# Selective state-space block with convolution, gating, layer norms and bitwise stage

A Trainium2 kernel in raw Bass, and a series of changes to it. Each change is traced through the code, then its result is given.

The kernel runs 48 tiles of 384 tokens, six to an image, with 16 state steps per tile; images 1 to 6 go through a hardware loop on each engine. The vector engine forms `uhg` (the pool engine does so for one step in four) and scans it, the scalar engine makes the decay `a`, the pool engine weighs the result, and the tensor engine sums it into `ps_y`. Between the steps of one tile, the queues carry normalisation, projections and convolution for following tiles, and gating, output projection, second layer norm and the `ffn` stages for earlier ones. The sync engine moves inputs, regrouped states, residuals and outputs by DMA. Counting semaphores such as `g_used`, `out_done`, `res_added` and `ln2_var` order the engines, and PSUM banks are shared between uses under those counts.

## The inputs

The reference program's inputs, by name, type and shape:

~~~text
x: float32 [8, 48, 48, 256]
L0_conv_W_in: float32 [256, 1024]
L0_conv_conv_k: float32 [3, 3, 1, 512]
L0_conv_W_xproj: float32 [512, 40]
L0_conv_W_dt: float32 [8, 512]
L0_conv_b_dt: float32 [512]
L0_conv_A_log: float32 [16]
L0_conv_Dskip: float32 [512]
L0_conv_W_dtN: float32 [512, 16]
L0_conv_b_dtN: float32 [16]
L0_conv_ln_g: float32 [512]
L0_conv_ln_b: float32 [512]
L0_conv_W_out: float32 [512, 256]
L0_conv_b_out: float32 [256]
~~~

## The kernel

This version passes the check below. Parts that the changes do not touch are left out, as marked.

~~~python
from contextlib import ExitStack
import concourse.bass as bass
from concourse import mybir
F32 = mybir.dt.float32
I32 = mybir.dt.int32
ALU = mybir.AluOpType
ACT = mybir.ActivationFunctionType
AX_X = mybir.AxisListType.X
P = 128
IMAGES, SIDE, DM = 8, 48, 256
DI, NS, DTR = 512, 16, 8
NC = DI // P
KM = DM // P
ROWS = 8
TOK = ROWS * SIDE
KT = TOK // P
TPB = SIDE // ROWS
TILES = IMAGES * TPB
BLOCKS = DI // 32
POOL_Q = 3
QS = 4
NG = 4
STEPS = NG * QS
RING = 4
XH_TILES = 3
XLN_TILES = 3
SEM_DMA = 16
B_ROW, C_ROW = 32, 64
XP_ROWS = 96
class Tile:
    def __init__(self, b, s):
        self.b, self.s = b, s
        self.idx = b * TPB + s
        self.half = b * (TPB // 2) + s // 2
    def at(self, n):
        return Tile(self.b, self.s + n)
    def exists(self):
        return not isinstance(self.b, int) or 0 <= self.idx < TILES
    def after(self, n):
        return not isinstance(self.b, int) or self.idx >= n
    def first_of_image(self):
        return self.s % TPB == 0
    def last_of_image(self):
        return self.s % TPB == TPB - 1
# ... lines 45 to 63 left out
def build(nc, x, W_in, conv_k, W_xproj, W_dt, b_dt, A_log, Dskip, W_dtN, b_dtN, ln_g, ln_b, W_out, b_out, out):
    x_tiles = x.rearrange("b (s r) w m -> (b s) (r w) m", r=ROWS).rearrange("i (k p) m -> i p k m", p=P)
    out_tiles = out.rearrange("b (s r) w m -> (b s) (r w) m", r=ROWS).rearrange("i (k p) m -> i p k m", p=P)
    with ExitStack() as ctx:
        def sb(name, shape, dt=F32):
            return ctx.enter_context(nc.sbuf_tensor(name, shape, dt))
        def pb(name):
            return ctx.enter_context(nc.psum_tensor(name, [P, 512], F32))
        def sem(name):
            return ctx.enter_context(nc.semaphore(name))
        win = sb("win", [P, KM, 2 * DI])
        wout = sb("wout", [P, NC, DM])
        wxp = sb("wxp", [P, NG, XP_ROWS])
        wdt = sb("wdt", [DTR + 1, DI])
        wdtn = sb("wdtn", [P, NG, B_ROW + NS])
        taps = sb("taps", [P, 3, BLOCKS])
        conv_w = sb("conv_w", [P, 3, BLOCKS, 32])
        ident = sb("ident", [P, P])
        mean_w = sb("mean_w", [P, P])
        nsum = sb("nsum", [P, 32])
# ... lines 84 to 86 left out
        bdtn = sb("bdtn", [P, 1])
        gam = sb("gam", [P, NG])
        bet = sb("bet", [P, NG])
        a4 = sb("a4", [P, QS])
        bout = sb("bout", [1, DM])
        ones_row = sb("ones_row", [1, P])
        one_c = sb("one_c", [P, 1])
        eps1 = sb("eps1", [P, 1])
        eps2 = sb("eps2", [P, 1])
        one_nc = sb("one_nc", [P, NC])
        idx16 = sb("idx16", [P, 16])
        score16 = sb("score16", [P, 16])
        xin = sb("xin", [P, KT, DM])
        st1 = sb("st1", [P, KT, 6])
        wait_pad1 = sb("wait_pad1", [P, 1])
        wait_pad2 = sb("wait_pad2", [P, 1])
        mv1 = sb("mv1", [P, KT, 2])
        rs1 = sb("rs1", [P, KT])
        xlnT = sb("xlnT", [P, XLN_TILES, KM, TOK])
# ... lines 106 to 148 left out
        bounce = nc.dram_tensor("bounce", [2, 2, NS, TOK], F32, kind="Internal").ap()
# ... lines 150 to 216 left out
        WEIGHT_DMAS = 3 + 4 * 3 + NG + 1 + NC + 2 + 2 * 4 + 3
        block = ctx.enter_context(nc.Block())
        @block.sync
        def _(sp):
            def load(dst, src):
                sp.dma_start(dst, src, allow_slow_non_contiguous=True).then_inc(weights_in, SEM_DMA)
            def load_weights():
                for y in range(3):
# ... lines 225 to 262 left out
            def load_x(t):
                if t.after(1):
                    sp.wait_ge(xt_done, t.idx * KM)
                sp.dma_start(xin[:], x_tiles[t.idx]).then_inc(xin_loaded, SEM_DMA)
# ... lines 267 to 284 left out
            def load_states(t):
# ... lines 286 to 288 left out
                if t.after(2):
                    sp.wait_ge(u_ready, t.at(-1).idx * STEPS)
                    sp.wait_ge(pool_u_ready, t.at(-1).idx * STEPS)
                    sp.wait_ge(g_ready, t.at(-1).idx * STEPS)
                    full = t.half * (4 * SEM_DMA)
                    sp.wait_ge(db4_loaded[par], full)
# ... lines 295 to 304 left out
            def load_residual(t):
                if t.after(1):
                    sp.wait_ge(out_stored, t.idx * SEM_DMA)
                sp.dma_start(res[:], x_tiles[t.idx]).then_inc(res_loaded, SEM_DMA)
            def store(t):
                sp.wait_ge(final_ready, t.idx + 1)
                sp.dma_start(out_tiles[t.idx], res[:]).then_inc(out_stored, SEM_DMA)
            def body(b):
                for s in range(TPB):
                    i = Tile(b, s)
                    load_group(i, 1)
                    if i.at(3).exists():
                        load_x(i.at(3))
                    if i.at(1).exists():
                        for g in range(NG):
                            load_stack(i.at(1), g)
                    load_group(i, 2)
                    load_group(i, 3)
                    if i.at(-2).exists():
                        store(i.at(-2))
                    if i.at(-1).exists():
                        load_residual(i.at(-1))
                    if i.at(1).exists():
                        load_group(i.at(1), 0)
                        load_states(i.at(1))
# ... lines 330 to 349 left out
        def _(pe):
            def transpose_x(t, ps_free):
                pe.wait_ge(xln_ready, t.idx + 1)
                for m in range(KM):
                    ps_free(m)
                    for k in range(KT):
                        mm = pe.transpose(ps_c[m][:, k * P:(k + 1) * P], xin[:, k, m * P:(m + 1) * P], ident[:])
                    mm.then_inc(xt_done, 1)
# ... lines 358 to 366 left out
            def conv(t, g, newest):
# ... lines 368 to 372 left out
                for dx in range(3):
                    for c in range(NC):
                        mm = pe.matmul(ps_c[g % 2][32 * c:32 * c + 32, 0:TOK], conv_w[:, dx, NG * c + g, :],
                                       xh4[:, g % 2, c, :, dx:dx + SIDE], start=dx == 0, stop=dx == 2,
                                       skip_group_check=True)
                mm.then_inc(conv_done, 1)
            def x_project(t):
                pe.wait_ge(xc_ready, t.idx * NG + NG)
                if t.after(2):
                    pe.wait_ge(centred, t.idx - 1)
                for g in range(NG):
                    mm = pe.matmul(ps_w[0][0:XP_ROWS, 0:TOK], wxp[:, g, :], xc[:, t.s % 2, g, :],
                                   start=g == 0, stop=g == NG - 1)
                mm.then_inc(xproj_done, 1)
            def dt_project(t):
                pe.wait_ge(xp_ready, t.idx + 1)
                if t.after(1):
                    pe.wait_ge(db_ready, t.idx)
                if t.after(3):
                    pe.wait_ge(res_added, t.idx * KT - 2 * KT)
                for g in range(NG):
                    pe.matmul(ps_dt[g][:, 0:TOK], wdt[:, g * P:(g + 1) * P], xp[0:DTR + 1, :],
                              start=True, stop=True).then_inc(dtp_done, 1)
            def dtn_project(t):
                pe.wait_ge(dt_ready, t.idx * NG + NG)
                for g in range(NG):
                    mm = pe.matmul(ps_d[0][0:B_ROW + NS, 0:TOK], wdtn[:, g, :], dt[:, g, :],
                                   start=g == 0, stop=g == NG - 1)
                mm.then_inc(dtn_done, 1)
            def sum_states(i, st):
                g, q = st // QS, st % QS
                bank = ps_y[g % 2]
                if q == 0:
# ... lines 406 to 408 left out
                    for c in range(NC):
                        mm = pe.matmul(bank[32 * c:32 * c + 32, 0:TOK], skip_w[:, g, c, :], x4[:, g % 2, c, :],
                                       start=True, stop=False, skip_group_check=True)
                    mm.then_inc(skip_added, QS)
                pe.wait_ge(g_ready, i.idx * STEPS + st + 1)
                for c in range(NC):
                    mm = pe.matmul(bank[32 * c:32 * c + 32, 0:TOK], nsum[:], uhg[:, st % RING, c, :],
                                   start=False, stop=q == QS - 1, skip_group_check=True)
                mm.then_inc(g_used, 1)
            def y_mean(t):
                pe.wait_ge(y_ready, t.idx * NG + NG)
                pe.wait_ge(sz_ready, t.idx * NG + NG)
                if t.after(1):
                    pe.wait_ge(res_added, t.idx * KT - KT + 2)
                for g in range(NG):
                    mm = pe.matmul(ps_w[0][:, 0:TOK], mean_w[:], y[:, t.s % 2, g, :], start=g == 0, stop=g == NG - 1)
                mm.then_inc(mean_done, 1)
            def y_var(t, lo, hi):
                if lo == 0:
                    pe.wait_ge(sz_ready, t.idx * NG + 3)
                    if t.after(1):
                        pe.wait_ge(res_added, t.idx * KT - KT + 1)
                for g in range(lo, hi):
                    pe.wait_ge(squared, t.idx * NG + g + 1)
                    pe.matmul(ps_w[1][:, 0:TOK], mean_w[:], sq[:, g, :],
                              start=g == 0, stop=g == NG - 1).then_inc(sq_used, 1)
            def z_project(t, g):
                bank = ps_w[1 - g % 2]
                if g == 0:
                    pe.wait_ge(xlnT_ready, t.idx * KM + KM)
                    if t.after(1):
                        pe.wait_ge(rstd_ready, t.idx)
                elif g == 1:
                    if t.at(1).exists():
                        pe.wait_ge(xp_ready, t.idx + 2)
                    if t.after(1):
# ... lines 445 to 451 left out
            def out_project(t, k):
                nxt = t.at(1)
                if k == 0:
                    pe.wait_ge(gated, t.idx * NG + NG)
                    pe.wait_ge(rstd_ready, t.idx + 1)
                    if nxt.exists():
                        pe.wait_ge(sz_ready, nxt.idx * NG + 3)
                elif k == 1:
                    pe.wait_ge(centred, t.idx + 1)
                    if nxt.exists():
                        pe.wait_ge(sz_ready, nxt.idx * NG + 4)
                else:
                    if t.after(1):
                        pe.wait_ge(res_added, t.idx * KT)
                    if nxt.at(1).exists():
                        pe.wait_ge(dt_ready, nxt.idx * NG + NG + 2)
                for g in range(NG):
                    pe.matmul(ps_out[k][:, 0:DM], y[:, t.s % 2, g, k * P:(k + 1) * P], wout[:, g, :],
                              start=g == 0, stop=False)
                pe.matmul(ps_out[k][:, 0:DM], ones_row[:], bout[:], start=False, stop=True).then_inc(out_done, 1)
            def body(b):
                for s in range(TPB):
                    i = Tile(b, s)
                    prev, nxt, ahead = i.at(-1), i.at(1), i.at(3)
                    for st in range(STEPS):
                        if nxt.exists():
                            if st == 7:
                                x_project(nxt)
                            if st == 8:
                                dt_project(nxt)
                        if st == 10:
                            z_project(i, 0)
                            z_project(i, 1)
                        if prev.exists() and st == 14:
                            out_project(prev, 0)
                            out_project(prev, 1)
                        if ahead.exists() and st == 15:
                            project(ahead, 2)
                            project(ahead, 3)
                        if st >= 2:
                            sum_states(i, st - 2)
                        elif prev.exists():
                            sum_states(prev, st + STEPS - 2)
                        if nxt.exists():
                            if 1 <= st <= NG:
                                conv(nxt, st - 1, nxt.at(1) if nxt.at(1).exists() else nxt)
                            if st == 12:
                                dtn_project(nxt)
                        if ahead.exists() and st == 12:
                            transpose_x(ahead, lambda m: pe.wait_ge(dt_ready, nxt.idx * NG + 3 + m))
                        if st == 11:
                            z_project(i, 2)
                            z_project(i, 3)
                        if prev.exists():
                            if st == 2:
                                y_mean(prev)
                            if st == 5:
                                y_var(prev, 0, NG)
                            if st == 14:
                                out_project(prev, 2)
                        if ahead.exists() and st == 13:
                            project(ahead, 0)
                            project(ahead, 1)
            def start_tile(t, ps_free):
                transpose_x(t, ps_free)
                for c in range(NC):
                    project(t, c)
# ... lines 519 to 535 left out
            body(IMAGES - 1)
            last = Tile(IMAGES - 1, TPB - 1)
            sum_states(last, STEPS - 2)
            sum_states(last, STEPS - 1)
            y_mean(last)
            y_var(last, 0, NG)
            for k in range(KT):
                out_project(last, k)
        @block.scalar
        def _(act):
            def decay(i, st):
                g, q = st // QS, st % QS
                if q == 0:
                    act.wait_ge(dt4_loaded[g % 2], i.idx * (8 * SEM_DMA) + (g // 2 + 1) * 4 * SEM_DMA)
                if i.after(1) or st > 1:
                    act.wait_ge(h_ready, i.idx * STEPS + st - 1)
                act.activation(a[:, st % 2], dt4[:, g % 2], ACT.Exp, scale=a4[:, q:q + 1]).then_inc(a_ready, 1)
            def ln1_log_var(t):
                act.wait_ge(ln1_var, t.idx + 1)
                if t.after(1):
                    act.wait_ge(xln_ready, t.idx)
                act.activation(rs1[:], mv1[:, :, 1], ACT.Ln, bias=eps1[:]).then_inc(ln1_log, 1)
            def ln1_scale(t):
                act.wait_ge(ln1_log, t.idx + 1)
                act.activation(rs1[:], rs1[:], ACT.Exp, scale=-0.5).then_inc(ln1_rstd, 1)
            def ln2_scale(t):
                act.wait_ge(ln2_var, t.idx + 1)
                if t.after(1):
                    act.wait_ge(final_ready, t.idx)
                act.activation(rs2[:], mv2[:, :, 1], ACT.Ln, bias=eps2[:]).then_inc(ln2_log, 1)
                act.wait_ge(ln2_log, t.idx + 1)
                act.activation(rs2[:], rs2[:], ACT.Exp, scale=-0.5).then_inc(ln2_rstd, 1)
            def copy_xlnT(t):
                for m in range(KM):
                    act.wait_ge(xt_done, t.idx * KM + m + 1)
                    if t.after(3) and m == 0:
                        act.wait_ge(z_done, t.idx * NG - 2 * NG)
                    act.activation(xlnT[:, t.s % XLN_TILES, m, :], ps_c[m][:, 0:TOK], ACT.Copy).then_inc(xlnT_ready, 1)
            def copy_xh(t, c):
                act.wait_ge(proj_done, t.idx * NC + c + 1)
                if t.after(3) and c == 0:
                    for n in range(2):
                        act.wait_ge(xh4_loaded[n], t.idx * (8 * SEM_DMA) - 8 * SEM_DMA)
                slot = t.s % XH_TILES
                act.activation(xh[:, c, slot * ROWS:(slot + 1) * ROWS, 1:1 + SIDE],
                               ps_c[c % 2][:, 0:TOK].rearrange("p (r w) -> p r w", r=ROWS), ACT.Copy) \
                   .then_inc(xh_ready, 1)
            def copy_xc(t, g):
                act.wait_ge(conv_done, t.idx * NG + g + 1)
                if t.after(2) and g == 0:
                    for n in range(2):
                        act.wait_ge(x4_loaded[n], t.idx * (8 * SEM_DMA) - 8 * SEM_DMA)
                act.activation(xc[:, t.s % 2, g, :], ps_c[g % 2][:, 0:TOK], ACT.Copy).then_inc(xc_ready, 1)
            def copy_xp(t):
                act.wait_ge(xproj_done, t.idx + 1)
                if t.after(1):
                    act.wait_ge(dtp_done, t.idx * NC)
                    act.wait_ge(db_ready, t.idx)
                    act.wait_ge(bounced, t.idx * (2 * SEM_DMA))
                act.activation(xp[:], ps_w[0][0:XP_ROWS, 0:TOK], ACT.Identity, bias=xp_one[:]).then_inc(xp_ready, 1)
# ... lines 596 to 602 left out
            def softplus_exp(t, g):
                act.wait_ge(sp_abs, t.idx * NG + g + 1)
                act.activation(dt[:, g, :], dt[:, g, :], ACT.Exp, scale=-1.0).then_inc(sp_exp, 1)
            def softplus_log(t, g):
                act.wait_ge(sp_exp, t.idx * NG + g + 1)
                act.activation(dt[:, g, :], dt[:, g, :], ACT.Ln, bias=one_c[:]).then_inc(sp_log, 1)
            def copy_y(i, g):
                act.wait_ge(g_used, i.idx * STEPS + QS * (g + 1))
                if i.after(2) and g == 0:
                    act.wait_ge(out_done, i.idx * KT - KT)
                act.activation(y[:, i.s % 2, g, :], ps_y[g % 2][:, 0:TOK], ACT.Copy).then_inc(y_ready, 1)
            def square(t, g):
                if g == 0:
                    act.wait_ge(centred, t.idx + 1)
                    if t.after(1):
                        act.wait_ge(sq_used, t.idx * NG)
                act.activation(sq[:, g, :], y[:, t.s % 2, g, :], ACT.Square).then_inc(squared, 1)
            def y_log_var(t):
                act.wait_ge(sq_used, t.idx * NG + NG)
                if t.after(1):
                    act.wait_ge(normed, t.idx * NG)
                act.activation(rstd[:], ps_w[1][:, 0:TOK], ACT.Ln, bias=eps2[:]).then_inc(var_log, 1)
            def y_scale(t):
                act.wait_ge(var_log, t.idx + 1)
                act.activation(rstd[:], rstd[:], ACT.Exp, scale=-0.5).then_inc(rstd_ready, 1)
            def gate(t, g):
                if t.after(1) and g == 0:
                    act.wait_ge(gated, t.idx * NG)
                act.wait_ge(z_done, t.idx * NG + g + 1)
                act.activation(sz[:, g, :], ps_w[1 - g % 2][:, 0:TOK], ACT.Silu).then_inc(sz_ready, 1)
            def body(b):
                for s in range(TPB):
                    i = Tile(b, s)
                    prev, nxt, ahead = i.at(-1), i.at(1), i.at(3)
                    for st in range(STEPS):
                        decay(i, st)
                        if st == 0 and i.after(1) and i.at(2).exists():
                            copy_xh(i.at(2), 2)
                            copy_xh(i.at(2), 3)
                        if nxt.exists():
                            if 3 <= st < 3 + NG:
                                copy_xc(nxt, st - 3)
                            if st == 8:
                                copy_xp(nxt)
                        if prev.exists():
                            if st == 1 and i.after(2):
                                ln2_scale(i.at(-2))
                            if st == 2:
                                copy_y(prev, 3)
                            if st == 5:
                                for g in range(NG):
                                    square(prev, g)
                            if st == 7:
                                y_log_var(prev)
                                y_scale(prev)
                        if st in (6, 10, 14):
                            copy_y(i, (st - 6) // 4)
                        if st == 9 and nxt.exists():
                            for g in range(NG):
                                softplus_abs(nxt, g)
                            for g in range(NG):
                                softplus_exp(nxt, g)
                        if st == 10:
                            if nxt.exists():
                                for g in range(NG):
                                    softplus_log(nxt, g)
                            if ahead.exists():
                                ln1_log_var(ahead)
                                ln1_scale(ahead)
                        if st == 11:
                            gate(i, 0)
                            gate(i, 1)
                        if st == 12:
                            gate(i, 2)
                            gate(i, 3)
                        if ahead.exists():
                            if st == 13:
                                copy_xlnT(ahead)
                            if st == 15:
                                copy_xh(ahead, 0)
                                copy_xh(ahead, 1)
            def ln1(t):
                ln1_log_var(t)
                ln1_scale(t)
            def copy_tile(t):
                copy_xlnT(t)
                for c in range(NC):
                    copy_xh(t, c)
# ... lines 691 to 708 left out
                softplus_log(t, g)
            ln1(Tile(0, 2))
            copy_tile(Tile(0, 2))
            act.wait_ge(masks_set, 2)
            body(0)
            with act.Fori(1, IMAGES - 1) as b:
                body(b)
            body(IMAGES - 1)
            last = Tile(IMAGES - 1, TPB - 1)
            ln2_scale(last.at(-1))
            copy_y(last, 3)
            for g in range(NG):
                square(last, g)
            y_log_var(last)
            y_scale(last)
            ln2_scale(last)
        FFN = 14
        @block.vector
        def _(dve):
            def step_input(i, st):
                g, q = st // QS, st % QS
                if q == 0:
                    dve.wait_ge(x4_loaded[g % 2], i.idx * (8 * SEM_DMA) + (g // 2 + 1) * 4 * SEM_DMA)
                if st == 0:
                    dve.wait_ge(db4_loaded[i.s % 2], i.half * (4 * SEM_DMA) + 4 * SEM_DMA)
                if i.after(1) or st >= RING:
                    dve.wait_ge(g_used, i.idx * STEPS + st - RING + 1)
                dve.tensor_tensor(uhg[:, st % RING], x4[:, g % 2],
                                  db4[:, i.s % 2, q:q + 1, :].broadcast_to([P, NC, TOK]), ALU.mult) \
                   .then_inc(u_ready, 2 if q == POOL_Q - 1 else 1)
            def recur(i, st):
                g, q = st // QS, st % QS
                if q == POOL_Q:
                    dve.wait_ge(pool_u_ready, i.idx * STEPS + QS * (g + 1))
                else:
                    dve.wait_ge(u_ready, i.idx * STEPS + st + (2 if q == POOL_Q - 1 else 1))
                dve.wait_ge(a_ready, i.idx * STEPS + st + 1)
                if not i.first_of_image():
                    dve.wait_ge(carry_saved, i.idx * STEPS - STEPS + st + 1)
                for c in range(NC):
                    h0 = 0.0 if i.first_of_image() else carry[:, st, c:c + 1]
                    ins = dve.tensor_tensor_scan(uhg[:, st % RING, c, :], a[:, st % 2, c, :], uhg[:, st % RING, c, :],
                                                 h0, ALU.mult, ALU.add)
                ins.then_inc(h_ready, 1)
            def ln1_stats(t):
                dve.wait_ge(xin_loaded, t.idx * SEM_DMA + SEM_DMA)
                for k in range(KT):
                    ins = dve.bn_stats(st1[:, k, :], xin[:, k, :])
                ins.then_inc(ln1_stat, 1)
            def ln1_aggregate(t):
                dve.wait_ge(ln1_stat, t.idx + 1)
                dve.memset(wait_pad1[:], 0.0)
                for k in range(KT):
                    ins = dve.bn_aggr(mv1[:, k, :], st1[:, k, :])
                ins.then_inc(ln1_var, 1)
            def ln1_apply(t):
                dve.wait_ge(ln1_var, t.idx + 1)
                dve.wait_ge(ln1_rstd, t.idx + 1)
                for k in range(KT):
                    ins = dve.tensor_scalar(xin[:, k, :], xin[:, k, :], mv1[:, k, 0:1], rs1[:, k:k + 1],
                                            ALU.subtract, ALU.mult)
                ins.then_inc(xln_ready, 1)
            def finish_dt(t, g):
                dve.wait_ge(sp_log, t.idx * NG + g + 1)
                dve.scalar_tensor_tensor(dt[:, g, :], ps_dt[g][:, 0:TOK], 0.0, dt[:, g, :],
                                         ALU.max, ALU.add).then_inc(dt_ready, 1)
            def make_db(t):
                dve.wait_ge(dtn_done, t.idx + 1)
# ... lines 777 to 780 left out
                dve.scalar_tensor_tensor(dbt[rows, :], ps_d[0][rows, 0:TOK], bdtn[rows, :], xp[rows, :],
                                         ALU.add, ALU.mult).then_inc(db_ready, 1)
            def centre(t):
                dve.wait_ge(mean_done, t.idx + 1)
                ys = y[:, t.s % 2]
                mean = ps_w[0][:, 0:TOK].unsqueeze(1).broadcast_to([P, NG, TOK])
                dve.tensor_tensor(ys, ys, mean, ALU.subtract).then_inc(centred, 1)
            def norm(t, g):
                if g == 0:
                    dve.wait_ge(rstd_ready, t.idx + 1)
                    dve.wait_ge(centred, t.idx + 1)
                ys = y[:, t.s % 2, g, :]
                dve.scalar_tensor_tensor(ys, ys, gam[:, g:g + 1], rstd[:], ALU.mult, ALU.mult).then_inc(normed, 1)
            def gate_y(t, g):
                dve.wait_ge(normed, t.idx * NG + g + 1)
                dve.wait_ge(sz_ready, t.idx * NG + g + 1)
                ys = y[:, t.s % 2, g, :]
                dve.scalar_tensor_tensor(ys, ys, bet[:, g:g + 1], sz[:, g, :], ALU.add, ALU.mult).then_inc(gated, 1)
            def add_residual(t, k):
                if k == 0:
                    dve.wait_ge(res_loaded, t.idx * SEM_DMA + SEM_DMA)
                dve.wait_ge(out_done, t.idx * KT + k + 1)
                dve.tensor_tensor(res[:, k, :], res[:, k, :], ps_out[k][:, 0:DM], ALU.add).then_inc(res_added, 1)
            def ln2_stats(t):
                dve.wait_ge(res_added, t.idx * KT + KT)
                for k in range(KT):
                    ins = dve.bn_stats(st2[:, k, :], res[:, k, :])
                ins.then_inc(ln2_stat, 1)
            def ln2_aggregate(t):
                dve.wait_ge(ln2_stat, t.idx + 1)
                dve.memset(wait_pad2[:], 0.0)
                for k in range(KT):
                    ins = dve.bn_aggr(mv2[:, k, :], st2[:, k, :])
                ins.then_inc(ln2_var, 1)
            def ffn_stage(t, n):
                if n == 0:
                    dve.wait_ge(ln2_rstd, t.idx + 1)
                    dve.wait_ge(ln2_var, t.idx + 1)
                else:
                    dve.wait_ge(ffn, t.idx * FFN + n)
                if n == 0:
                    for k in range(KT):
                        dve.tensor_scalar(hot[:, k, :], res[:, k, 0:64], mv2[:, k, 0:1], rs2[:, k:k + 1],
                                          ALU.subtract, ALU.mult)
                    dve.tensor_scalar(sc1[:], rs2[:], 1.0, None, ALU.add)
                    ins = dve.tensor_tensor(sc2[:], rs2[:], mv2[:, :, 0], ALU.mult)
                elif n == 1:
                    for k in range(KT):
                        dve.tensor_scalar(res[:, k, :], res[:, k, :], sc1[:, k:k + 1], sc2[:, k:k + 1],
                                          ALU.mult, ALU.subtract)
                    ins = dve.tensor_scalar(hot[:], hot[:], 0.5, None, ALU.is_gt)
                elif n == 2:
                    for w in range(3):
                        dve.tensor_tensor(score[:, :, w, :], hot[:, :, 32 + 8 * w:48 + 8 * w],
                                          score16[:].unsqueeze(1).broadcast_to([P, KT, 16]), ALU.mult)
                    ins = dve.tensor_tensor(amp[:], hot[:, :, 39], hot[:, :, 40], ALU.max)
                elif n == 3:
                    dve.scalar_tensor_tensor(amp[:], amp[:], 2.0, hot[:, :, 0], ALU.mult, ALU.mult)
                    ins = dve.tensor_reduce(best[:], score[:], AX_X, ALU.max)
                elif n == 4:
                    ins = dve.tensor_scalar(found[:], best[:], 0.0, None, ALU.is_gt)
                elif n == 5:
                    ins = dve.tensor_scalar(best[:], best[:], -1.0, 16.0, ALU.mult, ALU.add)
                elif n == 6:
                    ins = dve.tensor_tensor(nib[:], best[:], found[:], ALU.mult)
                elif n == 7:
                    ins = dve.scalar_tensor_tensor(val[:], nib[:, :, 1], 16.0, nib[:, :, 0], ALU.mult, ALU.add)
                elif n == 8:
                    dve.tensor_tensor(shl[:], val[:], nib[:, :, 2], ALU.logical_shift_left)
                    ins = dve.tensor_tensor(shr[:], val[:], nib[:, :, 2], ALU.logical_shift_right)
                elif n == 9:
                    ins = dve.tensor_single_scalar(shl[:], shl[:], 255, ALU.bitwise_and)
                elif n == 10:
                    ins = dve.tensor_tensor(dif[:], shl[:], shr[:], ALU.subtract)
                elif n == 11:
                    ins = dve.tensor_tensor(dif[:], dif[:], hot[:, :, 39], ALU.mult)
                elif n == 12:
                    ins = dve.tensor_tensor(resi[:], dif[:], shr[:], ALU.add)
                elif n == 13:
                    dve.tensor_single_scalar(rnib[:, :, 0], resi[:], 15, ALU.bitwise_and)
                    ins = dve.tensor_single_scalar(rnib[:, :, 1], resi[:], 4, ALU.logical_shift_right)
                ins.then_inc(ffn, 1)
            def ffn_mark(t):
                dve.wait_ge(ffn, t.idx * FFN + FFN)
                for w in range(2):
                    ins = dve.tensor_tensor(hots[:, :, w, :], rnib[:, :, w:w + 1].broadcast_to([P, KT, 16]),
                                            idx16[:].unsqueeze(1).broadcast_to([P, KT, 16]), ALU.is_equal)
                ins.then_inc(marked, 1)
            def ffn_weigh(t):
                dve.wait_ge(marked, t.idx * 3 + 1)
                for w in range(2):
                    ins = dve.tensor_tensor(hots[:, :, w, :], hots[:, :, w, :],
                                            amp[:].unsqueeze(2).broadcast_to([P, KT, 16]), ALU.mult)
                ins.then_inc(marked, 1)
            def ffn_add_low(t):
                dve.wait_ge(marked, t.idx * 3 + 2)
                dve.tensor_tensor(res[:, :, 64:80], res[:, :, 64:80], hots[:, :, 0, :], ALU.add).then_inc(marked, 1)
            def ffn_add_high(t):
                dve.wait_ge(marked, t.idx * 3 + 3)
                dve.tensor_tensor(res[:, :, 72:88], res[:, :, 72:88], hots[:, :, 1, :], ALU.add) \
                   .then_inc(final_ready, 1)
            def body(b):
                for s in range(TPB):
                    i = Tile(b, s)
                    before, prev, nxt, ahead = i.at(-2), i.at(-1), i.at(1), i.at(3)
                    for st in range(STEPS):
                        if st + 1 < STEPS and (st + 1) % QS != POOL_Q:
                            step_input(i, st + 1)
                        if before.exists():
                            if 2 <= st < 9:
                                ffn_stage(before, 2 * st - 4)
                            if st == 9:
                                ffn_mark(before)
                            if st == 10:
                                ffn_add_low(before)
                        if prev.exists():
                            if st == 4:
                                centre(prev)
                            if st == 8:
                                for g in range(NG):
                                    norm(prev, g)
                            if st == 10:
                                for g in range(NG):
                                    gate_y(prev, g)
                            if st == 15:
                                add_residual(prev, 0)
                                add_residual(prev, 1)
                        if nxt.exists():
                            if st == 11:
                                for g in range(NG):
                                    finish_dt(nxt, g)
                            if st == 13:
                                make_db(nxt)
                        if ahead.exists():
                            if st == 6:
                                ln1_stats(ahead)
                            if st == 7:
                                ln1_aggregate(ahead)
                        recur(i, st)
                        if before.exists():
                            if 2 <= st < 9:
                                ffn_stage(before, 2 * st - 3)
                            if st == 9:
                                ffn_weigh(before)
                            if st == 10:
                                ffn_add_high(before)
                        if ahead.exists() and st == 10:
                            ln1_apply(ahead)
                        if prev.exists() and st == 15:
                            add_residual(prev, 2)
                            ln2_stats(prev)
                            ln2_aggregate(prev)
                    if nxt.exists():
                        step_input(nxt, 0)
            def finish(t):
                for n in range(FFN):
                    ffn_stage(t, n)
                ffn_mark(t)
                ffn_weigh(t)
                ffn_add_low(t)
                ffn_add_high(t)
# ... lines 942 to 963 left out
            for g in range(NG):
                for c in range(NC):
                    ins = dve.tensor_scalar(skip_w[:, g, c, :], nsum[:], dskip4[:, g, c:c + 1], 0.25,
                                            ALU.mult, ALU.mult)
            ins.then_inc(masks_set, 1)
            dve.wait_ge(a_exp, 1)
            dve.tensor_scalar(a4[:], a4[:], -1.0, None, ALU.mult).then_inc(masks_set, 1)
            dve.wait_ge(idx_set, 2)
            ln1_stats(Tile(0, 2))
# ... lines 973 to 975 left out
                finish_dt(t, g)
            ln1_apply(Tile(0, 2))
            make_db(t)
            step_input(t, 0)
            body(0)
            with dve.Fori(1, IMAGES - 1) as b:
                body(b)
            body(IMAGES - 1)
            last = Tile(IMAGES - 1, TPB - 1)
            finish(last.at(-1))
            centre(last)
            for g in range(NG):
                norm(last, g)
            for g in range(NG):
                gate_y(last, g)
            for k in range(KT):
                add_residual(last, k)
            ln2_stats(last)
            ln2_aggregate(last)
            finish(last)
        @block.gpsimd
        def _(pool):
            def weigh(i, st):
                q = st % QS
                pool.wait_ge(h_ready, i.idx * STEPS + st + 1)
                if st == 0:
                    pool.wait_ge(c4_loaded[i.s % 2], i.half * (4 * SEM_DMA) + 4 * SEM_DMA)
                slot = uhg[:, st % RING]
                pool.tensor_tensor(carry[:, st, :], slot[:, :, TOK - 1], one_nc[:], ALU.mult).then_inc(carry_saved, 1)
                pool.wait_ge(carry_saved, i.idx * STEPS + st + 1)
                pool.tensor_tensor(slot, slot, c4[:, i.s % 2, q:q + 1, :].broadcast_to([P, NC, TOK]), ALU.mult) \
                    .then_inc(g_ready, 1)
            def pool_input(i, g):
                st = QS * g + POOL_Q
                pool.wait_ge(x4_loaded[g % 2], i.idx * (8 * SEM_DMA) + (g // 2 + 1) * 4 * SEM_DMA)
                pool.wait_ge(db4_loaded[i.s % 2], i.half * (4 * SEM_DMA) + 4 * SEM_DMA)
                if i.after(1) or st >= RING:
                    pool.wait_ge(g_used, i.idx * STEPS + st - RING + 1)
                pool.tensor_tensor(uhg[:, st % RING], x4[:, g % 2],
                                   db4[:, i.s % 2, POOL_Q:POOL_Q + 1, :].broadcast_to([P, NC, TOK]), ALU.mult) \
                    .then_inc(pool_u_ready, QS)
            def body(b):
                for s in range(TPB):
                    for st in range(STEPS):
                        if st % QS == POOL_Q - 2:
                            pool_input(Tile(b, s), st // QS)
                        weigh(Tile(b, s), st)
            pool.memset(one_nc[:], 1.0)
            pool.memset(ident[:], 0.0).then_inc(ident_set, 1)
            pool.wait_ge(ident_set, 1)
            pool.affine_select(out=ident[:], in_=ident[:], compare_op=ALU.not_equal, fill=1.0, base=0,
                               pattern=[[-1, P]], channel_multiplier=1).then_inc(ident_set, 1)
            pool.memset(nsum[:], 0.0).then_inc(nsum_set, 1)
            for k in range(4):
                pool.wait_ge(nsum_set, k + 1)
                pool.affine_select(out=nsum[:], in_=nsum[:], compare_op=ALU.not_equal, fill=1.0, base=-32 * k,
                                   pattern=[[-1, 32]], channel_multiplier=1).then_inc(nsum_set, 1)
            pool.memset(xp_one[:], 0.0).then_inc(nsum_set, 1)
            pool.wait_ge(nsum_set, 6)
            pool.affine_select(out=xp_one[:], in_=xp_one[:], compare_op=ALU.not_equal, fill=1.0, base=-DTR,
                               pattern=[[0, 1]], channel_multiplier=1).then_inc(nsum_set, 1)
            pool.iota(idx16[:], pattern=[[1, 16]], base=0, channel_multiplier=0,
                      allow_small_or_imprecise_dtypes=True).then_inc(idx_set, 1)
            pool.iota(score16[:], pattern=[[-1, 16]], base=16, channel_multiplier=0,
                      allow_small_or_imprecise_dtypes=True).then_inc(idx_set, 1)
            body(0)
            with pool.Fori(1, IMAGES - 1) as b:
                body(b)
            body(IMAGES - 1)
_INS = ['x', 'L0_conv_W_in', 'L0_conv_conv_k', 'L0_conv_W_xproj', 'L0_conv_W_dt', 'L0_conv_b_dt', 'L0_conv_A_log',
        'L0_conv_Dskip', 'L0_conv_W_dtN', 'L0_conv_b_dtN', 'L0_conv_ln_g', 'L0_conv_ln_b', 'L0_conv_W_out',
        'L0_conv_b_out']
_OUTS = [((IMAGES, SIDE, SIDE, DM), 'float32')]
def kernel(**inputs):
# ... lines 1050 to 1055 left out
    for name in _INS:
        a = _np.ascontiguousarray(inputs[name])
        arrays[f"in_{name}_dram"] = a
        args.append(nc.dram_tensor(f"in_{name}_dram", a.shape, _mybir.dt.from_np(a.dtype), kind="ExternalInput").ap())
    for i, (shape, dtype) in enumerate(_OUTS):
        dt = _mybir.dt.from_np(_np.dtype(dtype))
        args.append(nc.dram_tensor(f"out_{i}_dram", shape, dt, kind="ExternalOutput").ap())
# ... lines 1063 to 1067 left out
~~~

## The check

Each version is built for the chip and then run in the instruction-level simulator with its race detector on. The run must end, and the outputs must be finite and agree with the reference within bounds. A version can fail by a data race (a PSUM bank conflict among them), a semaphore race, a deadlock, NaN or inf, wrong values, a read of memory that it has not written, or a refusal by the build. The simulator fills memory that was never written with NaN and refuses most reads of bytes that still belong to an earlier tile.

## Change 1, to the kernel above

~~~diff
--- before.py
+++ after.py
@@ -558,6 +558,10 @@
             def ln1_scale(t):
                 act.wait_ge(ln1_log, t.idx + 1)
                 act.activation(rs1[:], rs1[:], ACT.Exp, scale=-0.5).then_inc(ln1_rstd, 1)
+            def copy_res(t):
+                for k in range(KT):
+                    act.wait_ge(out_done, t.idx * KT + k + 1)
+                    act.activation(res[:, k, :], ps_out[k][:, 0:DM], ACT.Copy).then_inc(res_added, 1)
             def ln2_scale(t):
                 act.wait_ge(ln2_var, t.idx + 1)
                 if t.after(1):
@@ -639,13 +643,15 @@
                         if st == 0 and i.after(1) and i.at(2).exists():
                             copy_xh(i.at(2), 2)
                             copy_xh(i.at(2), 3)
+                        if st == 15 and prev.exists():
+                            copy_res(prev)
                         if nxt.exists():
                             if 3 <= st < 3 + NG:
                                 copy_xc(nxt, st - 3)
                             if st == 8:
                                 copy_xp(nxt)
                         if prev.exists():
-                            if st == 1 and i.after(2):
+                            if st == 2 and i.after(2):
                                 ln2_scale(i.at(-2))
                             if st == 2:
                                 copy_y(prev, 3)
@@ -721,6 +727,7 @@
                 square(last, g)
             y_log_var(last)
             y_scale(last)
+            copy_res(last)
             ln2_scale(last)
         FFN = 14
         @block.vector
@@ -796,13 +803,10 @@
                 dve.wait_ge(sz_ready, t.idx * NG + g + 1)
                 ys = y[:, t.s % 2, g, :]
                 dve.scalar_tensor_tensor(ys, ys, bet[:, g:g + 1], sz[:, g, :], ALU.add, ALU.mult).then_inc(gated, 1)
-            def add_residual(t, k):
-                if k == 0:
-                    dve.wait_ge(res_loaded, t.idx * SEM_DMA + SEM_DMA)
-                dve.wait_ge(out_done, t.idx * KT + k + 1)
-                dve.tensor_tensor(res[:, k, :], res[:, k, :], ps_out[k][:, 0:DM], ALU.add).then_inc(res_added, 1)
             def ln2_stats(t):
                 dve.wait_ge(res_added, t.idx * KT + KT)
+                if t.after(1):
+                    dve.wait_ge(ln2_var, t.idx)
                 for k in range(KT):
                     ins = dve.bn_stats(st2[:, k, :], res[:, k, :])
                 ins.then_inc(ln2_stat, 1)
@@ -887,11 +891,11 @@
                         if st + 1 < STEPS and (st + 1) % QS != POOL_Q:
                             step_input(i, st + 1)
                         if before.exists():
-                            if 2 <= st < 9:
-                                ffn_stage(before, 2 * st - 4)
-                            if st == 9:
+                            if 3 <= st < 10:
+                                ffn_stage(before, 2 * st - 6)
+                            if st == 10:
                                 ffn_mark(before)
-                            if st == 10:
+                            if st == 11:
                                 ffn_add_low(before)
                         if prev.exists():
                             if st == 4:
@@ -902,9 +906,6 @@
                             if st == 10:
                                 for g in range(NG):
                                     gate_y(prev, g)
-                            if st == 15:
-                                add_residual(prev, 0)
-                                add_residual(prev, 1)
                         if nxt.exists():
                             if st == 11:
                                 for g in range(NG):
@@ -918,18 +919,17 @@
                                 ln1_aggregate(ahead)
                         recur(i, st)
                         if before.exists():
-                            if 2 <= st < 9:
-                                ffn_stage(before, 2 * st - 3)
-                            if st == 9:
+                            if 3 <= st < 10:
+                                ffn_stage(before, 2 * st - 5)
+                            if st == 10:
                                 ffn_weigh(before)
-                            if st == 10:
+                            if st == 11:
                                 ffn_add_high(before)
                         if ahead.exists() and st == 10:
                             ln1_apply(ahead)
-                        if prev.exists() and st == 15:
-                            add_residual(prev, 2)
-                            ln2_stats(prev)
-                            ln2_aggregate(prev)
+                        if before.exists() and st == 0:
+                            ln2_stats(before)
+                            ln2_aggregate(before)
                     if nxt.exists():
                         step_input(nxt, 0)
             def finish(t):
@@ -982,14 +982,14 @@
                 body(b)
             body(IMAGES - 1)
             last = Tile(IMAGES - 1, TPB - 1)
+            ln2_stats(last.at(-1))
+            ln2_aggregate(last.at(-1))
             finish(last.at(-1))
             centre(last)
             for g in range(NG):
                 norm(last, g)
             for g in range(NG):
                 gate_y(last, g)
-            for k in range(KT):
-                add_residual(last, k)
             ln2_stats(last)
             ln2_aggregate(last)
             finish(last)
~~~

The change replaces vector-engine `add_residual` with a scalar-engine `copy_res` that writes `ps_out` into `res`, and moves `ln2_stats`, `ln2_aggregate`, `ln2_scale` and the `ffn` steps later. Two things are to be checked: whether the residual that `load_residual` brings into `res` is part of the value `copy_res` leaves there, and whether every `copy_res` write is ordered after that load, which signals `res_loaded`.

The tensor engine fills `ps_out[k]` from `y` with `wout` and from `ones_row` with `bout`; `res` is an operand of none of these matmuls. `copy_res` then runs `ACT.Copy` into `res[:, k, :]`, all 256 columns for each of the 3 values of `k`. The residual is overwritten and `res` would hold the projection alone. That is a value fault, which shows only when finished outputs are compared.

The load is `sp.dma_start(res[:], x_tiles[t.idx]).then_inc(res_loaded, SEM_DMA)`. The wait that put a compute write behind it, `dve.wait_ge(res_loaded, t.idx * SEM_DMA + SEM_DMA)` in `add_residual`, is deleted. `copy_res` waits for `out_done` alone, and for `k` 0 the matmuls behind that count wait for `gated`, `rstd_ready` and `sz_ready`, not for the load. The Trainium skill's page on DMA states that only the full semaphore count shows that data has landed.

So from the first `copy_res` on, a DMA write and a scalar-engine write of `res` are unordered. This race is met while the kernel still runs, before any comparison.

Verdict: it fails with a data race.

Result: the version failed with a data race.

~~~text
RaceCondition: Single-core race (core 0)
WRITE(res) without proper synchronization with prior op WRITE(res) that updates res_loaded to 16, but this WRITE only waited on res_loaded >= 0. The prior op is SDMA packets on HWDGE queue of SP (qSPDynamicHW) engines 0,1,2,3,4,5,6,7,8,9,10,11,12,13,14,15 (#175 on engine 0).
Prior Instruction I-276 :  SP DMACopy out=[dt.float32@res_set:[[768, 128], [256, 3], [1, 256]]] in=[dt.float32@in_x_dram_set:[[256, 128], [32768, 3], [1, 256]]] queue=qSPDynamicHW mode=Copy oob_is_err=True cce_op=AluOpType.bypass single_packet=False ant_dge_precooked=True  update:S[res_loaded]+=16
Current Instruction I-7283 : ACT Activation wait:S[out_done]>=1 out=[dt.float32@res_set:[[768, 128], [1, 256]]] in=[dt.float32@ps_w1_set:[[512, 128], [1, 256]], 0, 1, 0] func=ActivationFunctionType.Copy  update:S[res_added]++1
~~~

## Change 2, to the kernel above

This one passes the check and is taken as given; a later change starts from it.

~~~diff
--- before.py
+++ after.py
@@ -558,6 +558,10 @@
             def ln1_scale(t):
                 act.wait_ge(ln1_log, t.idx + 1)
                 act.activation(rs1[:], rs1[:], ACT.Exp, scale=-0.5).then_inc(ln1_rstd, 1)
+            def copy_res(t):
+                for k in range(KT):
+                    act.wait_ge(out_done, t.idx * KT + k + 1)
+                    act.activation(res[:, k, :], ps_out[k][:, 0:DM], ACT.Copy).then_inc(res_added, 1)
             def ln2_scale(t):
                 act.wait_ge(ln2_var, t.idx + 1)
                 if t.after(1):
~~~

## Change 3, on top of change 2

~~~diff
--- before.py
+++ after.py
@@ -465,9 +465,12 @@
                         pe.wait_ge(res_added, t.idx * KT)
                     if nxt.at(1).exists():
                         pe.wait_ge(dt_ready, nxt.idx * NG + NG + 2)
+                if k == 0:
+                    pe.wait_ge(res_loaded, t.idx * SEM_DMA + SEM_DMA)
+                pe.matmul(ps_out[k][:, 0:DM], ident[:], res[:, k, :], start=True, stop=False)
                 for g in range(NG):
                     pe.matmul(ps_out[k][:, 0:DM], y[:, t.s % 2, g, k * P:(k + 1) * P], wout[:, g, :],
-                              start=g == 0, stop=False)
+                              start=False, stop=False)
                 pe.matmul(ps_out[k][:, 0:DM], ones_row[:], bout[:], start=False, stop=True).then_inc(out_done, 1)
             def body(b):
                 for s in range(TPB):
@@ -643,13 +646,15 @@
                         if st == 0 and i.after(1) and i.at(2).exists():
                             copy_xh(i.at(2), 2)
                             copy_xh(i.at(2), 3)
+                        if st == 15 and prev.exists():
+                            copy_res(prev)
                         if nxt.exists():
                             if 3 <= st < 3 + NG:
                                 copy_xc(nxt, st - 3)
                             if st == 8:
                                 copy_xp(nxt)
                         if prev.exists():
-                            if st == 1 and i.after(2):
+                            if st == 2 and i.after(2):
                                 ln2_scale(i.at(-2))
                             if st == 2:
                                 copy_y(prev, 3)
@@ -725,6 +730,7 @@
                 square(last, g)
             y_log_var(last)
             y_scale(last)
+            copy_res(last)
             ln2_scale(last)
         FFN = 14
         @block.vector
@@ -800,13 +806,10 @@
                 dve.wait_ge(sz_ready, t.idx * NG + g + 1)
                 ys = y[:, t.s % 2, g, :]
                 dve.scalar_tensor_tensor(ys, ys, bet[:, g:g + 1], sz[:, g, :], ALU.add, ALU.mult).then_inc(gated, 1)
-            def add_residual(t, k):
-                if k == 0:
-                    dve.wait_ge(res_loaded, t.idx * SEM_DMA + SEM_DMA)
-                dve.wait_ge(out_done, t.idx * KT + k + 1)
-                dve.tensor_tensor(res[:, k, :], res[:, k, :], ps_out[k][:, 0:DM], ALU.add).then_inc(res_added, 1)
             def ln2_stats(t):
                 dve.wait_ge(res_added, t.idx * KT + KT)
+                if t.after(1):
+                    dve.wait_ge(ln2_var, t.idx)
                 for k in range(KT):
                     ins = dve.bn_stats(st2[:, k, :], res[:, k, :])
                 ins.then_inc(ln2_stat, 1)
@@ -891,11 +894,11 @@
                         if st + 1 < STEPS and (st + 1) % QS != POOL_Q:
                             step_input(i, st + 1)
                         if before.exists():
-                            if 2 <= st < 9:
-                                ffn_stage(before, 2 * st - 4)
-                            if st == 9:
+                            if 3 <= st < 10:
+                                ffn_stage(before, 2 * st - 6)
+                            if st == 10:
                                 ffn_mark(before)
-                            if st == 10:
+                            if st == 11:
                                 ffn_add_low(before)
                         if prev.exists():
                             if st == 4:
@@ -906,9 +909,6 @@
                             if st == 10:
                                 for g in range(NG):
                                     gate_y(prev, g)
-                            if st == 15:
-                                add_residual(prev, 0)
-                                add_residual(prev, 1)
                         if nxt.exists():
                             if st == 11:
                                 for g in range(NG):
@@ -922,18 +922,17 @@
                                 ln1_aggregate(ahead)
                         recur(i, st)
                         if before.exists():
-                            if 2 <= st < 9:
-                                ffn_stage(before, 2 * st - 3)
-                            if st == 9:
+                            if 3 <= st < 10:
+                                ffn_stage(before, 2 * st - 5)
+                            if st == 10:
                                 ffn_weigh(before)
-                            if st == 10:
+                            if st == 11:
                                 ffn_add_high(before)
                         if ahead.exists() and st == 10:
                             ln1_apply(ahead)
-                        if prev.exists() and st == 15:
-                            add_residual(prev, 2)
-                            ln2_stats(prev)
-                            ln2_aggregate(prev)
+                        if before.exists() and st == 0:
+                            ln2_stats(before)
+                            ln2_aggregate(before)
                     if nxt.exists():
                         step_input(nxt, 0)
             def finish(t):
@@ -986,14 +985,14 @@
                 body(b)
             body(IMAGES - 1)
             last = Tile(IMAGES - 1, TPB - 1)
+            ln2_stats(last.at(-1))
+            ln2_aggregate(last.at(-1))
             finish(last.at(-1))
             centre(last)
             for g in range(NG):
                 norm(last, g)
             for g in range(NG):
                 gate_y(last, g)
-            for k in range(KT):
-                add_residual(last, k)
             ln2_stats(last)
             ln2_aggregate(last)
             finish(last)
~~~

The change adds the residual on the tensor engine through an `ident` matmul of `res`, copies the sum back with `copy_res`, and moves layer-norm and `ffn` steps later. Two things are to be checked: whether the new `res_loaded` wait in `out_project` can always be met through `store` and `load_residual`, and whether the `ident` matmul alone opens each `ps_out` accumulation and the later ones add to it.

`load_residual(t)` waits for `out_stored` at 16 per earlier tile, hence for `store(t-1)` and its `final_ready`. `ffn_add_high` for tile t-1 stands at vector step 11 of the body of tile t+1; the new wait stands at tensor step 14 of that body. Up to step 11 the vector engine asks at most `g_used` 9 of that tile, in `step_input(i, 12)`, supplied by `sum_states(i, 8)` at tensor step 10; `finish_dt` rests on `dt_project` at step 8. The statistics of tile t-1 use its `out_project`, one body earlier. Ahead of the load in the sync queue, `load_group(i, 3)` refills slots last read by group 1, whose sums end at tensor step 9. Every matmul the load depends on is issued before the wait. In the tail, `finish(last.at(-1))` needs nothing from `out_project(last, k)`.

Each bank takes six consecutive matmuls: `ident` with `start=True`, four from `y` and one from `ones_row` with `start=False`. By the Trainium skill's PSUM page, the opening matmul clears the bank's written bits and sets its own; later ones add where bits are set. `ident` covers the same 128 partitions and columns `0:DM`. `out_done` rises on the sixth, so `copy_res` overwrites `res[:, k, :]` after `ident` has read it.

Verdict: it passes the check.

Result: the version passed the check.

## Change 4, on top of change 3

~~~diff
--- before.py
+++ after.py
@@ -390,6 +390,7 @@
                     pe.wait_ge(db_ready, t.idx)
                 if t.after(3):
                     pe.wait_ge(res_added, t.idx * KT - 2 * KT)
+                    pe.wait_ge(ln2_stat, t.idx - 2)
                 for g in range(NG):
                     pe.matmul(ps_dt[g][:, 0:TOK], wdt[:, g * P:(g + 1) * P], xp[0:DTR + 1, :],
                               start=True, stop=True).then_inc(dtp_done, 1)
@@ -420,6 +421,7 @@
                 pe.wait_ge(sz_ready, t.idx * NG + NG)
                 if t.after(1):
                     pe.wait_ge(res_added, t.idx * KT - KT + 2)
+                    pe.wait_ge(ln2_stat, t.idx)
                 for g in range(NG):
                     mm = pe.matmul(ps_w[0][:, 0:TOK], mean_w[:], y[:, t.s % 2, g, :], start=g == 0, stop=g == NG - 1)
                 mm.then_inc(mean_done, 1)
@@ -646,15 +648,15 @@
                         if st == 0 and i.after(1) and i.at(2).exists():
                             copy_xh(i.at(2), 2)
                             copy_xh(i.at(2), 3)
-                        if st == 15 and prev.exists():
-                            copy_res(prev)
+                        if st == 0 and i.at(-2).exists():
+                            copy_res(i.at(-2))
                         if nxt.exists():
                             if 3 <= st < 3 + NG:
                                 copy_xc(nxt, st - 3)
                             if st == 8:
                                 copy_xp(nxt)
                         if prev.exists():
-                            if st == 2 and i.after(2):
+                            if st == 1 and i.after(2):
                                 ln2_scale(i.at(-2))
                             if st == 2:
                                 copy_y(prev, 3)
@@ -724,6 +726,7 @@
                 body(b)
             body(IMAGES - 1)
             last = Tile(IMAGES - 1, TPB - 1)
+            copy_res(last.at(-1))
             ln2_scale(last.at(-1))
             copy_y(last, 3)
             for g in range(NG):
@@ -811,7 +814,7 @@
                 if t.after(1):
                     dve.wait_ge(ln2_var, t.idx)
                 for k in range(KT):
-                    ins = dve.bn_stats(st2[:, k, :], res[:, k, :])
+                    ins = dve.bn_stats(st2[:, k, :], ps_out[k][:, 0:DM])
                 ins.then_inc(ln2_stat, 1)
             def ln2_aggregate(t):
                 dve.wait_ge(ln2_stat, t.idx + 1)
@@ -821,6 +824,7 @@
                 ins.then_inc(ln2_var, 1)
             def ffn_stage(t, n):
                 if n == 0:
+                    dve.wait_ge(res_added, t.idx * KT + KT)
                     dve.wait_ge(ln2_rstd, t.idx + 1)
                     dve.wait_ge(ln2_var, t.idx + 1)
                 else:
@@ -930,9 +934,9 @@
                                 ffn_add_high(before)
                         if ahead.exists() and st == 10:
                             ln1_apply(ahead)
-                        if before.exists() and st == 0:
-                            ln2_stats(before)
-                            ln2_aggregate(before)
+                        if prev.exists() and st == 15:
+                            ln2_stats(prev)
+                            ln2_aggregate(prev)
                     if nxt.exists():
                         step_input(nxt, 0)
             def finish(t):
@@ -985,8 +989,6 @@
                 body(b)
             body(IMAGES - 1)
             last = Tile(IMAGES - 1, TPB - 1)
-            ln2_stats(last.at(-1))
-            ln2_aggregate(last.at(-1))
             finish(last.at(-1))
             centre(last)
             for g in range(NG):
~~~

The change makes `ln2_stats` read `ps_out` at step 15, moves `copy_res` to step 0 of the following tile, and adds `ln2_stat` waits on the tensor engine. Two things are to be checked: whether the `res_added` wait kept in `ln2_stats` can be met by `copy_res` in its new place, and whether every later write to the `ps_out` banks follows the `ln2_stats` reads.

`ln2_stats(t)` runs after `recur(i, 15)` in the body of tile t+1 and waits for `res_added` at 3t+3. `copy_res(t)` stands at scalar step 0 of the next body, behind `decay`, which needs `h_ready` through step 14 of tile t+1 and the `dt4_loaded` of `load_group(i.at(1), 0)` in the sync body of that tile, and two `copy_xh` calls, fed by `project` at tensor step 15. The vector engine has already run those scans, and `out_project(t, k)` was issued at tensor step 14. For tile 46 `copy_res(last.at(-1))` opens the scalar tail. Bodies 2 to 47 and the tail give 48 * 3 = 144 increments.

The guards show the sharing: `y_var` and `y_mean` on `ps_w` and `dt_project` on `ps_dt` wait for `res_added`. In the body of tile t+2, `y_mean(t+1)` at step 2 now also waits for `ln2_stat` t+1, raised by the last `bn_stats` of tile t; `y_var`, `x_project` and `z_project` follow it in the tensor queue. `dt_project(t+3)` at step 8 waits for the same count. The Trainium skill's PSUM page forbids two engines reading one bank and quadrant together; the kept `res_added` wait puts the scalar reads first.

Verdict: it passes the check.

Result: the version passed the check.

## Change 5, on top of change 3

~~~diff
--- before.py
+++ after.py
@@ -806,10 +806,13 @@
                 dve.wait_ge(sz_ready, t.idx * NG + g + 1)
                 ys = y[:, t.s % 2, g, :]
                 dve.scalar_tensor_tensor(ys, ys, bet[:, g:g + 1], sz[:, g, :], ALU.add, ALU.mult).then_inc(gated, 1)
+            def add_residual(t, k):
+                if k == 0:
+                    dve.wait_ge(res_loaded, t.idx * SEM_DMA + SEM_DMA)
+                dve.wait_ge(out_done, t.idx * KT + k + 1)
+                dve.tensor_tensor(res[:, k, :], res[:, k, :], ps_out[k][:, 0:DM], ALU.add).then_inc(res_added, 1)
             def ln2_stats(t):
                 dve.wait_ge(res_added, t.idx * KT + KT)
-                if t.after(1):
-                    dve.wait_ge(ln2_var, t.idx)
                 for k in range(KT):
                     ins = dve.bn_stats(st2[:, k, :], res[:, k, :])
                 ins.then_inc(ln2_stat, 1)
~~~

The change defines `add_residual` on the vector engine without calling it, and removes the `ln2_var` wait from `ln2_stats`. Two things are to be checked: whether the `bn_stats` writes to `st2` remain ordered after the previous tile's `bn_aggr` reads through some other wait, and whether `res_added` still counts `KT` per tile from `copy_res` alone.

`ln2_stats(t)` writes `st2` with three `bn_stats`; the earlier readers are the three `bn_aggr` of `ln2_aggregate(t-1)`, the last of which raises `ln2_var` to t. Between them in the vector queue stands `ffn_stage(t-1, 0)`, at step 3 of the body whose step 0 held `ln2_aggregate(t-1)`. It waits for `ln2_var` at `t.idx + 1` of its own tile, which is t. `ln2_stats(t)` comes at step 0 of the next body, behind that wait. In the tail, `finish(last.at(-1))` begins with `ffn_stage(46, 0)` and its wait for 47, ahead of `ln2_stats(last)`. The removed wait repeated a count already met on the same engine.

In the version it starts from, the scalar engine calls `copy_res(prev)` at step 15 for tiles 0 to 46 and `copy_res(last)` in its tail. Each call loops over `range(KT)` and adds 1 per `k`, so 48 * 3 = 144 increments arise, 3t+3 after tile t. That is the count `ln2_stats(t)` awaits. The new `add_residual` is a definition that neither the body nor the tail calls, so it adds nothing.

Verdict: it passes the check.

Result: the version passed the check.

## Change 6, to the kernel above

~~~diff
--- before.py
+++ after.py
@@ -982,14 +982,14 @@
                 body(b)
             body(IMAGES - 1)
             last = Tile(IMAGES - 1, TPB - 1)
+            ln2_stats(last.at(-1))
+            ln2_aggregate(last.at(-1))
             finish(last.at(-1))
             centre(last)
             for g in range(NG):
                 norm(last, g)
             for g in range(NG):
                 gate_y(last, g)
-            for k in range(KT):
-                add_residual(last, k)
             ln2_stats(last)
             ln2_aggregate(last)
             finish(last)
~~~

The change edits the vector engine's tail, adding `ln2_stats` and `ln2_aggregate` for `last.at(-1)` and removing the `add_residual` loop for `last`. Two things are to be checked: whether `res_added` reaches the count that `ln2_stats(last)` waits for, and whether `ln2_stat` and `ln2_var` still rise once per tile, as `ln2_aggregate`, `ln2_scale` and `ffn_stage` count them.

`add_residual` increments `res_added` once per call. The body calls it three times for `prev`, which over 48 tiles covers tiles 0 to 46 and gives 47 * 3 = 141. The deleted loop held the three calls for `last`. `ln2_stats(last)` waits for 47 * 3 + 3 = 144, so the vector queue would stop there for good. Another fault lies before it.

Step 15 of the last body already runs `ln2_stats(prev)` and `ln2_aggregate(prev)` for the tile that the new tail lines name. Both `ln2_stat` and `ln2_var` reach 47 there, and the repetition takes them to 48, the count of `last`. Step 15 ends with `bn_aggr(mv2[:, k, :], st2[:, k, :])`, which reads `st2`. Next in the queue is `ln2_stats(last.at(-1))`, whose one wait, `res_added` at 141, is already met. Its `bn_stats(st2[:, k, :], res[:, k, :])` writes the same rows with no wait on `ln2_var` between, so the write races with those reads, ahead of the stuck wait. As `res` is unchanged, equal bytes are rewritten, so the rewrite by itself would not change `st2`.

Verdict: it fails with a data race.

Result: the version failed with a data race.

~~~text
RaceCondition: Single-core race (core 0)
WRITE(st2) without proper synchronization with prior op READ(st2) which is DVE instruction #6809, but this WRITE is only synchronized with DVE instructions through #6807.
Prior Instruction I-15026 : DVE BNStatsAggregate out=[dt.float32@mv2_set:[[6, 128], [1, 2]]] in=[dt.float32@st2_set:[[18, 128], [1, 6]]] 
Current Instruction I-15030 : DVE BNStats wait:S[res_added]>=141 out=[dt.float32@st2_set:[[18, 128], [1, 6]]] in=[dt.float32@res_set:[[768, 128], [1, 256]]] 
~~~
